# A change to a kernel

A Trainium2 kernel in raw Bass. Each change is traced through the code before it is run; then its result is given, and at the end why.

## The inputs

The reference program's inputs, by name, type and shape:

~~~text
x: float32 [2, 1024, 256]
ctx_1024: float32 [2, 77, 256]
fside_1x16xSxS2_0: float32 [1, 16, 1024, 77]
mask_Bx1x1xS2_ff0: float32 [2, 1, 1, 77]
L0_attn_Wq: float32 [256, 256]
L0_attn_Wk: float32 [256, 256]
L0_attn_Wv: float32 [256, 256]
L0_attn_Wff: float32 [256, 256]
L0_attn_bff: float32 [256]
L0_xattn_Wq: float32 [256, 1024]
L0_xattn_Wk: float32 [256, 1024]
L0_xattn_Wv: float32 [256, 1024]
L0_xattn_Wo: float32 [1024, 256]
L0_xattn_bo: float32 [256]
L0_ffn_ln_g: float32 [256]
L0_ffn_ln_b: float32 [256]
L0_ffn_attn_w: float32 [256, 256]
L0_ffn_attn_b: float32 [256]
L0_ffn_gate_w: float32 [256, 8]
L0_ffn_w1: float32 [8, 256, 1024]
L0_ffn_b1: float32 [8, 1024]
L0_ffn_w2: float32 [8, 1024, 256]
L0_ffn_b2: float32 [8, 256]
L0_ffn_next_w: float32 [256, 256]
L0_ffn_next_b: float32 [256]
L1_attn_adj_rows: int32 [32768]
L1_attn_adj_cols: int32 [32768]
L1_attn_adj_vals: float32 [32768]
L1_attn_wq: float32 [256, 64]
L1_attn_wk: float32 [256, 64]
L1_attn_wv_w: float32 [256, 256]
L1_attn_wv_b: float32 [256]
L1_attn_qkv_w: float32 [256, 1536]
L1_attn_out_w: float32 [512, 256]
L1_attn_out_b: float32 [256]
L1_attn_conv_w: float32 [8, 1, 33, 1]
L1_xattn_Wq: float32 [256, 1024]
L1_xattn_Wk: float32 [256, 1024]
L1_xattn_Wv: float32 [256, 1024]
L1_xattn_Wo: float32 [1024, 256]
L1_ffn_Wg: float32 [8, 256, 256]
L1_ffn_Wu: float32 [8, 256, 256]
L1_ffn_Wd: float32 [8, 256, 256]
L1_ffn_Wr: float32 [256, 8]
L1_ffn_temperature: float32 [1]
~~~

## The kernel

This version passes the check below. Parts that the changes do not touch are left out, as marked.

~~~python
import math
from contextlib import ExitStack
import numpy as np
import concourse.bass as bass
from concourse import mybir
F32 = mybir.dt.float32
F32R = mybir.dt.float32r
BF16 = mybir.dt.bfloat16
I32 = mybir.dt.int32
ALU = mybir.AluOpType
ACT = mybir.ActivationFunctionType
AX = mybir.AxisListType.X
class Signal:
    def __init__(self, sem, raised=0):
        self.sem, self.raised, self.base, self.step = sem, raised, raised, 1
    def up(self):
        self.raised += self.step
        return self.sem, self.step
    def take(self, step):
        self.base, self.step = self.raised, step
# ... lines 21 to 27 left out
    def wait_ge(self, signal, n):
        self.wait_value(signal, signal.base + n * signal.step)
# ... lines 30 to 33 left out
    def step(self, ins, signal=None):
        signal = signal or self.order
        ins.then_inc(*signal.up())
        self.wait_ge(signal, signal.count)
# ... lines 38 to 45 left out
        orders = [self.lasting() for _ in range(5)]
        self.pe, self.dve, self.act, self.pool, self.sp = [
            Engine(e, o) for e, o in zip((nc.tensor, nc.vector, nc.scalar, nc.gpsimd, nc.sync), orders)]
        self.orders = orders
        self.ends, self.stages, self.begin = [], 0, self.lasting()
    def lasting(self, step=1):
        return self.idle.pop(0).take(step)
    def semaphore_for(self, step=1):
# ... lines 54 to 56 left out
    def signals(self, n, step=1):
        return [self.semaphore_for(step) for _ in range(n)]
# ... lines 59 to 81 left out
    def sb(self, c, name, shape, dt=F32):
        self.places[name] = self.nc.sbuf_base
        return c.enter_context(self.nc.sbuf_tensor(name, shape, dt))
    def over(self, name, first, skip, shape, dt=F32R):
        return self.nc.alloc_sbuf_tensor_at(name, shape, dt, offset=self.places[first] + skip)
def mm(pe, o, l, r, first=True, last=True):
    return pe.e.matmul(o, l, r, start=first, stop=last, skip_group_check=True)
def tt(v, o, a, b, op):
    return v.e.tensor_tensor(o, a, b, op)
def ts(v, o, a, s1, s2, op0, op1):
    if op1 is None:
        return v.e.tensor_scalar(o, a, s1, None, op0)
    return v.e.tensor_scalar(o, a, s1, s2, op0, op1)
def sst(v, o, a, s, b, op0, op1):
    return v.e.scalar_tensor_tensor(out=o, in0=a, scalar=s, in1=b, op0=op0, op1=op1)
# ... lines 97 to 104 left out
    for job in jobs:
# ... lines 106 to 112 left out
        self.K = K
        nc, sb = K.nc, K.sb
# ... lines 115 to 169 left out
        ins = ts(v, self.PL[:, 2:3], self.PL[:, 0:1], 64.0, None, ALU.is_lt, None)
# ... lines 171 to 175 left out
        ins = ts(v, self.PL[:, 2:3], self.PL[:, 2:3], 2.0 ** 100, None, ALU.mult, None)
# ... lines 177 to 194 left out
        ins = ts(v, self.GP[:, 1:2], self.PL[:, 0:1], -log4, 95 * log4, ALU.mult, ALU.add)
# ... lines 196 to 258 left out
    def send(self, g, n=1, lots=4):
        for _ in range(n):
            k = self.sent
            if k < 256 and k // 64 < lots:
                self.sent += 1
                g.wait_ge(self.ready_dve, k // 64 + 1)
                g.wait_ge(self.zero_out, 17)
                if k:
                    g.wait_ge(self.added[(k - 1) % 2], (k - 1) // 2 + 1)
                g.e.indirect_dma_start(self.adj, bass.IndirectOffsetOnAxis(ap=self.IXE[:, k:k + 1], axis=0),
                                       self.EE[:, k:k + 1], None,
                                       compute_op=ALU.add).then_inc(*self.added[k % 2].up())
# ... lines 271 to 273 left out
def halves(ap):
    return ap.rearrange("p (c n) -> p c n", c=2)
# ... lines 276 to 287 left out
    SA = K.SA
    for i in range(16):
        before(i)
        ins = v.e.bn_stats(SA[:, i, 0:6], K.X[:, i, :])
    v.step(ins)
    for i in range(16):
        ins = v.e.bn_aggr(SA[:, i, 6:8], SA[:, i, 0:6])
# ... lines 295 to 302 left out
def stage_a(K, block):
    A, X, XT, ident, bank = K.A, K.X, K.XT, K.ident, K.bank
    pe, v, s, g, sp = K.pe, K.dve, K.act, K.pool, K.sp
    c = ExitStack()
    sb = K.sb
# ... lines 308 to 313 left out
    QS = [sb(c, f"a_QS{i}", [128, 2, 1024], F32R) for i in range(3)]
    KS = [sb(c, f"a_KS{i}", [128, 2, 1024], F32R) for i in range(3)]
    HL = K.HL
# ... lines 317 to 319 left out
    WL = [PB[NP - 2 + i][:, 0, :].rearrange("p (k n) -> p k n", k=2) for i in range(2)]
    WP = [sb(c, f"a_{n}", [128, 2, 256]) for n in ("WQ", "WK")]
    WV = sb(c, "a_WV", [128, 2, 256])
# ... lines 323 to 339 left out
    xt_pe, xt_act, prep_pe, prep_act, prep_dve, prepv_pe, prepv_act = K.signals(7)
    smax_pe, smax_dve, mrow_dve, mrow_pe, mt_act, st_pe, st_act, pv_pe = K.signals(8)
    cx_in, ct_pe, ct_act = K.landing(), K.semaphore_for(), K.semaphore_for()
    ou_act, sel_pe, rb_dve, rq_dve, out_pe, out_dve, var_dve, sd_act, norm_done, xn_pe, xn_act = K.signals(11)
# ... lines 344 to 387 left out
        step = 4
# ... lines 389 to 442 left out
    jobs = list(schedule())
    nth = numbered(jobs)
    place, couples, singles = {("edges",): 7}, 0, 0
    for job in jobs:
        if job[0] in ("s", "out") or job[:3] == ("prep", 0, 0) or job == ("scale", 15):
# ... lines 448 to 451 left out
        elif job[0] in ("st", "xt", "prep", "prep_v", "turn", "ctx", "m") or job[0] == "sums":
# ... lines 453 to 455 left out
    for job in jobs:
# ... lines 457 to 468 left out
        for job in jobs:
# ... lines 470 to 582 left out
    def vector(_):
# ... lines 584 to 593 left out
        for job in jobs:
# ... lines 595 to 630 left out
            elif kind == "scale" and a[0] == 15:
# ... lines 632 to 634 left out
                for h in range(2):
                    cols = slice(256 * h, 256 * h + 256)
# ... lines 637 to 658 left out
    def stack(q, k, part):
# ... lines 660 to 664 left out
        S, parts = ((QS, (0, 1, 0)), (KS, (2, 2, 3)))[part % 2]
# ... lines 666 to 668 left out
    def scalar(_):
        s.wait_ge(eps_pool, 1)
        for job in jobs:
# ... lines 672 to 681 left out
            elif kind == "prep":
                b, gi, half, which = a
                cols = slice(half * 512, half * 512 + 512)
# ... lines 685 to 732 left out
            elif kind == "root":
                r, = a
                s.wait_ge(var_dve, r + 1)
                s.e.activation(K.SA[:, ROOTS[r], 9], K.SA[:, ROOTS[r], 7], ACT.Sqrt,
                               bias=K.epsc[:, 0:1]).then_inc(*sd_act.up())
    def gpsimd(_):
        g.step(g.e.memset(ident[:, :], 0.0))
        g.step(g.e.affine_select(out=ident[:, :], in_=ident[:, :], compare_op=ALU.not_equal, fill=1.0, base=0,
                                 pattern=[[-1, 128]], channel_multiplier=1), ident_pool)
# ... lines 742 to 748 left out
        g.step(g.e.affine_select(out=sel[:, :].rearrange("p (a b) -> p a b", a=4),
                                 in_=sel[:, :].rearrange("p (a b) -> p a b", a=4),
                                 compare_op=ALU.not_equal, fill=1.0, base=-16, pattern=[[-32, 4], [0, 32]],
                                 channel_multiplier=1), sel_pool)
        for job in jobs:
# ... lines 754 to 791 left out
        for job in jobs:
# ... lines 793 to 848 left out
class Weights:
    def __init__(self, K, WQ, WK, WV=None, WO=None):
        self.WQ, self.WK, self.WV, self.WO = WQ, WK, WV, WO
        self.wq_in, self.wk_in, self.wv_in, self.wo_in = [K.lasting(16) for _ in range(4)]
    def load(self, sp, A, which, name):
        if which in "qk":
            W, landed = (self.WQ, self.wq_in) if which == "q" else (self.WK, self.wk_in)
            for k in range(2):
                dma(sp, W[k], A[name][128 * k:128 * k + 128, :]).then_inc(*landed.up())
        else:
            W, landed = (self.WV, self.wv_in) if which == "v" else (self.WO, self.wo_in)
            dma(sp, W, A[name].rearrange("(c p) n -> p c n", p=128)).then_inc(*landed.up())
def stage_ctx(K, block, pre, scale, W, gate=None):
    A, X, XT, CT, bank = K.A, K.X, K.XT, K.CT, K.bank
    pe, v, s, g, sp = K.pe, K.dve, K.act, K.pool, K.sp
# ... lines 864 to 866 left out
    def sb(c, name, shape, area=None):
        if first:
            return K.sb(c, name, shape)
        area = area or ROOM
        size = 4 * math.prod(shape[1:])
        area[1] += -(-size // 32) * 32
        return K.over(name, area[0], area[1] - -(-size // 32) * 32, shape, F32)
# ... lines 874 to 903 left out
    wo_pe, y_dve, yb_dve, bm_pool, xt_pe, xt_act, xl_dve, var_dve, sd_act = K.signals(9)
# ... lines 905 to 983 left out
    jobs = list(schedule())
    nth = numbered(jobs)
    place, n = {}, 0
    for job in jobs:
        if job[0] in ("k", "wt", "vt"):
# ... lines 989 to 1004 left out
        for job in jobs:
# ... lines 1006 to 1119 left out
    def vector(_):
        K.behind(v)
        for job in jobs:
# ... lines 1123 to 1201 left out
            elif kind == "xt" and first:
                i, = a
                cols = slice(128 * i, 128 * i + 128)
# ... lines 1205 to 1218 left out
        for job in jobs:
# ... lines 1220 to 1290 left out
        for job in jobs:
# ... lines 1292 to 1305 left out
    def sync(_):
        def bias(*tiles):
# ... lines 1308 to 1319 left out
        for job in jobs:
# ... lines 1321 to 1343 left out
def stage_c(K, block):
    A, X, XT, ident, bank = K.A, K.X, K.XT, K.ident, K.bank
    pe, v, s, g, sp = K.pe, K.dve, K.act, K.pool, K.sp
    E = K.edges
    c = ExitStack()
    sb = K.sb
# ... lines 1350 to 1370 left out
    XH = [K.coarse[:, k, :] for k in range(2)]
# ... lines 1372 to 1384 left out
    wo_pe, wo_dve, var_dve, sd_act, norm_done, stat_dve, xt_pe, xt_act = K.signals(8)
    W = 32
# ... lines 1387 to 1514 left out
    jobs = list(schedule())
# ... lines 1516 to 1523 left out
    def tensor(_):
# ... lines 1525 to 1529 left out
        def product(w, P, bk, src):
            b = P // 8
            pe.wait_ge(ws_dve, 2 * P + 2 - w)
            if b:
                pe.wait_ge(fine_in, 2 if P > 8 else 1)
            fine = WVF if P > 8 else WOF
            high, low = WS[w]
            parts = [(W, part, k) for k in range(2) for W, part in (
# ... lines 1538 to 1541 left out
        for job in jobs:
            kind, *a = job
            if kind == "prep_k":
                P, half = a
# ... lines 1546 to 1549 left out
                product(1, P, bk, src).then_inc(*k_pe.up())
# ... lines 1551 to 1560 left out
            elif kind == "s":
                w, j = a
                P = w // 2
                kh, qt = divmod(j, 4)
                pe.wait_ge(qh_act, w + 1)
                pe.wait_ge(kh_act, 2 * P + kh + 1)
# ... lines 1567 to 1579 left out
            elif kind == "st":
                w, kt = a
                P, t = w // 2, 8 * w + kt
                bk = 2 + 2 * (t % 2)
                cols = slice(kt * 128, kt * 128 + 128)
                pe.wait_ge(ql_dve, w + 1)
                pe.wait_ge(kl_dve, 2 * P + kt // 4 + 1)
# ... lines 1587 to 1661 left out
    def vector(_):
        K.behind(v)
        for job in jobs:
            kind, *a = job
            if kind == "fine":
                P, w = a
                v.wait_ge(ws_act, 2 * P + 2 - w)
# ... lines 1669 to 1671 left out
            elif kind == "prep_k":
                P, half = a
                cols = slice(half * 512, half * 512 + 512)
                v.wait_ge(kh_act, nth[job])
                tt(v, KL[P % 2][:, cols], bank(prep_bank(P, True)), KH[P % 2][:, cols].bitcast(F32), ALU.subtract).then_inc(*kl_dve.up())
            elif kind == "prep_q":
                w, = a
                v.wait_ge(qh_act, w + 1)
                tt(v, QL[w % 3][:, :], bank(prep_bank(w // 2, False)), QH[w % 3][:, :].bitcast(F32), ALU.subtract).then_inc(*ql_dve.up())
# ... lines 1681 to 1725 left out
            elif kind == "out":
# ... lines 1727 to 1733 left out
                if t >= 7:
                    ins.then_inc(*var_dve.up())
            elif kind == "root":
                r, = a
                v.wait_ge(sd_act, r + 1)
                v.step(v.e.reciprocal(K.SA[:, ROOTS[r], 8], K.SA[:, ROOTS[r], 9]))
            elif kind == "norm":
# ... lines 1741 to 1743 left out
                v.step(v.e.bn_stats(K.SA[:, t, 0:6], X[:, t, :]))
                v.e.bn_aggr(K.SA[:, t, 6:8], K.SA[:, t, 0:6]).then_inc(*stat_dve.up())
    def scalar(_):
        K.behind(s)
        for job in jobs:
            kind, *a = job
            if kind == "coarse":
                P, w = a
                if P and w:
                    s.wait_ge(k_pe, 2 * P)
                elif P:
                    s.wait_ge(q_pe, 2 * P)
                if P % 8 == 1:
                    s.wait_ge(v_pe, 16 * (P // 8 + 1))
                for k in range(2):
                    ins = s.e.copy(WS[w][0][:, k, :], weight(w, P, k))
                ins.then_inc(*ws_act.up())
            elif kind == "prep_k":
                P, half = a
                cols = slice(half * 512, half * 512 + 512)
                s.wait_ge(k_pe, nth[job])
                if P > 1:
                    s.wait_ge(st_pe, 16 * (P - 1))
                s.e.copy(KH[P % 2][:, cols], bank(prep_bank(P, True))).then_inc(*kh_act.up())
            elif kind == "prep_q":
# ... lines 1769 to 1772 left out
                s.e.copy(QH[w % 3][:, :], bank(prep_bank(w // 2, False))).then_inc(*qh_act.up())
# ... lines 1774 to 1782 left out
            elif kind == "turn_ou":
                w, = a
                b, u = divmod(w, 16)
                p, qh = divmod(u, 2)
# ... lines 1787 to 1791 left out
                s.e.copy(OT[:, p, qh * 512:qh * 512 + 512], bank(6)).then_inc(*ou_act.up())
            elif kind == "sum" and not direct(a[0]):
# ... lines 1794 to 1797 left out
                s.e.copy(SR[:, :], bank(7)).then_inc(*sr_act.up())
            elif kind == "turn_x":
# ... lines 1800 to 1805 left out
                s.e.copy(halves(K.LS[:, kt % 4, :]), halves(bank(x_bank(b, kt))[:, 0:256])).then_inc(*xv_act.up())
            elif kind == "prep_v":
# ... lines 1808 to 1811 left out
                s.e.copy(VV[:, kt, 0:512], bank(2 + 2 * (kt % 2))).then_inc(*v_act.up())
            elif kind == "root":
                r, = a
                s.wait_ge(var_dve, r + 1)
                s.e.activation(K.SA[:, ROOTS[r], 9], K.SA[:, ROOTS[r], 7], ACT.Sqrt,
                               bias=K.epsc[:, 0:1]).then_inc(*sd_act.up())
            elif kind == "turn":
                t, = a
                s.wait_ge(xt_pe, t + 1)
                s.e.copy(XT[:, :, t * 128:t * 128 + 128], halves(bank(turn_bank(t))[:, 0:256])).then_inc(*xt_act.up())
    def gpsimd(_):
# ... lines 1823 to 1826 left out
        for job in jobs:
            kind, *a = job
            if kind == "send":
                E.send(g, a[0])
# ... lines 1831 to 1836 left out
            elif kind == "scale":
                w, = a
                b, u = divmod(w, 16)
                p, qh = divmod(u, 2)
# ... lines 1841 to 1847 left out
    def sync(_):
        K.behind(sp)
        for job in jobs:
# ... lines 1851 to 1887 left out
            elif kind == "recip":
# ... lines 1889 to 1894 left out
                for h in range(2):
                    dma(sp, RB[w % 2][64 * h:64 * h + 64, :],
                        rdram[64 * h:64 * h + 64, :].rearrange("p k -> (p k)").rearrange("(o n) -> o n", o=1).broadcast_to(
# ... lines 1898 to 1900 left out
def row(K, name, n=256):
    return K.A[name].rearrange("(o d) -> o d", o=1).broadcast_to([128, n])
class Consts:
    def __init__(self, K):
        self.CR = K.over("f_CR", "LS", 0, [84, 128], F32)
        self.AW = K.over("f_AW", "LS", 512, [128, 2, 256], F32)
        self.cr_in, self.aw_in = K.lasting(16), K.lasting(16)
    def load(self, sp, A):
        for place, name in ((slice(0, 64), "L0_ffn_b1"), (slice(64, 80), "L0_ffn_b2")):
            dma(sp, self.CR[place, :], A[name].rearrange("e (f p) -> (e f) p", p=128)).then_inc(*self.cr_in.up())
        for place, name in ((slice(80, 82), "L0_ffn_ln_g"), (slice(82, 84), "L0_ffn_ln_b")):
            dma(sp, self.CR[place, :], A[name].rearrange("(f p) -> f p", p=128)).then_inc(*self.cr_in.up())
        dma(sp, self.AW[:, :, :], A["L0_ffn_attn_w"].rearrange("(c p) n -> p c n", p=128)).then_inc(*self.aw_in.up())
def stage_f(K, block):
    A, X, XT, bank = K.A, K.X, K.XT, K.bank
# ... lines 1916 to 1929 stand in the diff
    CR, AW = K.consts.CR, K.consts.AW
    cr_in, aw_in = K.consts.cr_in, K.consts.aw_in
    rows_in, nw_in, ahead_in = [K.landing() for _ in range(3)]
# ... lines 1933 to 1944 stand in the diff
        for i in range(20):
            if i < 16:
                yield "turn", i
            if 2 <= i < 18:
# ... lines 1949 to 1975 stand in the diff
        pe.e.transpose(bank(0)[:, 0:84], CR[:, :], K.ident[0:84, 0:84]).then_inc(*cc_pe.up())
        for job in jobs:
            kind, *a = job
            if kind == "turn":
                i, = a
                pe.wait_ge(n_dve, i + 1)
# ... lines 1982 to 1984 left out
            elif kind == "a":
                t, = a
                bk = 4 + t % 2
                pe.wait_ge(nt_act, 2 * (t + 1))
                pe.wait_ge(aw_in, 1)
                if t > 1:
                    pe.wait_ge(a_dve, t - 1)
                mm(pe, bank(bk)[:, 0:256], XT[:, 0, 128 * t:128 * t + 128], AW[:, 0, :], True, False)
# ... lines 1993 to 2042 stand in the diff
    def vector(_):
        K.behind(v)
        def norm(i):
            if i > 3:
                v.wait_ge(nt_pe, i - 3)
            standard(K, v, i, TN[:, i % 4, :]).then_inc(*n_dve.up())
        def normed(n):
            standard(K, v, tiles[n], X[:, tiles[n], :]).then_inc(*x_dve.up())
        v.wait_ge(sd_act, 1)
        v.step(v.e.reciprocal(SA[:, :, 8], SA[:, :, 9]))
# ... lines 2053 to 2055 left out
        v.e.tensor_copy(CC[:, :], bank(0)[:, 0:84]).then_inc(*cc_dve.up())
        norm(3)
        for job in jobs:
            kind, *a = job
            if kind == "a":
                t, = a
                v.wait_ge(a_pe, t + 1)
# ... lines 2063 to 2084 stand in the diff
                if r:
# ... lines 2086 to 2117 stand in the diff
        v.wait_ge(xt_act, 16)
        for m in range(2):
            ins = landmarks(m, 6, 8)
        ins.then_inc(*xl_dve.up())
    def landmarks(m, first, last):
        a, b = 8 * m + first, 8 * m + last
        return v.e.tensor_reduce(K.ahead.XL[:, :, 8 * a:8 * b],
                                 XT[:, :, 128 * a:128 * b].rearrange("p c (m l) -> p c m l", l=16), AX, ALU.add)
    def scalar(_):
        K.behind(s)
        s.e.activation(SA[:, :, 9], SA[:, :, 7], ACT.Sqrt, bias=K.epsc[:, 0:1]).then_inc(*sd_act.up())
        s.wait_ge(cc_dve, 1)
        for job in jobs:
            kind, *a = job
            if kind == "turn":
                i, = a
                s.wait_ge(nt_pe, i + 1)
                for k in range(2):
                    s.e.activation(XT[:, k, i * 128:i * 128 + 128], bank(2 + i % 2)[:, 128 * k:128 * k + 128], ACT.Identity,
                                   bias=CC[:, 82 + k:83 + k], scale=CC[:, 80 + k:81 + k]).then_inc(*nt_act.up())
# ... lines 2138 to 2157 stand in the diff
                s.wait_ge(var_dve, r + 1)
                s.e.activation(by_half[:, :, es, 9], by_half[:, :, es, 7], ACT.Sqrt, bias=K.epsc[:, 0:1]).then_inc(*root_act.up())
            elif kind == "xt":
                n, = a
                i = tiles[n]
                s.wait_ge(xt_pe, n + 1)
# ... lines 2164 to 2170 stand in the diff
            dma(sp, W, A[name].rearrange("(c p) n -> p c n", p=128)).then_inc(*landed.up())
        dma(sp, AB[:, :], row(K, "L0_ffn_attn_b")).then_inc(*rows_in.up())
# ... lines 2173 to 2180 stand in the diff
            if e == 3:
                K.ahead.load(sp, A, ahead_in)
    K.run(block, tensor, vector, scalar, gpsimd, sync)
    c.close()
class Ahead:
    def __init__(self, K, c):
        sb = K.sb
# ... lines 2188 to 2195 left out
        self.K = K
    def load(self, sp, A, landed):
        for name, W in (("L1_attn_qkv_w", self.WA[:, :, :]), ("L1_attn_wv_w", self.WVW[:, :, :]),
                        ("L1_attn_out_w", self.WOUT[:, :, :]), ("L1_attn_wq", self.WQK[:, :, 0:64]),
                        ("L1_attn_wk", self.WQK[:, :, 64:128])):
            dma(sp, W, A[name].rearrange("(c p) n -> p c n", p=128)).then_inc(*landed.up())
# ... lines 2202 to 2204 left out
def stage_d(K, block, W1, tiles):
    A, X, XT, bank = K.A, K.X, K.XT, K.bank
    pe, v, s, g, sp = K.pe, K.dve, K.act, K.pool, K.sp
    adj = K.edges.adj
# ... lines 2209 to 2212 left out
    sb = K.sb
    VV = sb(c, "d_VV", [128, 8, 512])
    EN = sb(c, "d_EN", [128, 16, 256])
# ... lines 2216 to 2224 left out
    M = {n: sb(c2, "d_" + n, [128, 4, 64]) for n in ("AT", "z", "zT", "xzT", "t", "I4", "W3", "W2")}
# ... lines 2226 to 2234 left out
    WQ, WK, WV, WO = tiles
# ... lines 2236 to 2242 left out
    wt_pe, wt_act, wt_dve, l_pe, l_act, lb_dve, fill_pool, i4_dve, bo_pool = K.signals(9)
    a2_pe, a2s_dve, a2e_act, a2_dve, col_pe, rm_dve, rmt_pe, inv_dve, sc_pe, sc_dve, at_pe, at_dve, z0_dve = K.signals(13)
    xz_pe, xzT_pe, xzT_act, t7_dve, p15_pe, t15_dve, p13_pe, t13_dve, z_pe, zT_pe, z_dve, zT_act = K.signals(12)
    v_pe, v_act, m_pe, m_act, b_pe, b_dve = K.signals(6)
    r3_pe, m3_dve, e3_act, r3_dve, t3_pe, t3_act, w3_pe, w3_dve = K.signals(8)
    r1_pe, s1_dve, e1_act, p1_dve, t1_pe, a1_act, w2_pe, w2_dve = K.signals(8)
    o_pe, o_act, o_dve, e_pe, eb_dve, en_dve, en_pool, et_pe, et_act = K.signals(9)
    q_pe, q_act, adj_pe, ar_dve, x2_dve = K.signals(5)
    mx_dve, mxt_pe, neg_dve, bc_pe, bc_dve, ex_act, tot_pe, al_dve = K.signals(8)
# ... lines 2252 to 2330 left out
    jobs = list(schedule())
    nth = numbered(jobs)
    place, n = {}, 4
    for job in jobs:
        if job[0] in ("wt", "v", "m", "b", "s3", "t3", "w3", "s1", "t1", "o"):
# ... lines 2336 to 2338 left out
        elif job[0] in ("e", "et", "qk", "adj"):
# ... lines 2340 to 2344 left out
    def tensor(_):
# ... lines 2346 to 2350 left out
        def product(o, left, right, done):
            for p in range(4):
                for h in range(2):
                    rows = slice(64 * h, 64 * h + 64)
                    ins = mm(pe, o[rows, p, :], left[rows, p, :], right[rows, p, :])
            ins.then_inc(*done.up())
        for job in jobs:
# ... lines 2358 to 2510 left out
            elif kind == "o":
# ... lines 2512 to 2526 left out
                ins.then_inc(*o_pe.up())
                free[bk] = [(o_dve if p % 2 else o_act, nth[job] // 2 if p % 2 else (nth[job] + 1) // 2)]
            elif kind == "e":
# ... lines 2530 to 2533 left out
                pe.wait_ge(o_dve, 2 * (i // 4 + 1))
# ... lines 2535 to 2567 left out
    def vector(_):
# ... lines 2569 to 2571 left out
        for h in range(2):
            rows = slice(64 * h, 64 * h + 64)
            v.e.tensor_copy(M["I4"][rows, :, :],
                            K.ident[rows, 64 * h:64 * h + 64].unsqueeze(1).broadcast_to([64, 4, 64])).then_inc(*i4_dve.up())
        for job in jobs:
# ... lines 2577 to 2677 left out
                v.e.tensor_copy(M["W2"][:, :, :], low(2)).then_inc(*w2_dve.up())
# ... lines 2679 to 2716 left out
        for job in jobs:
# ... lines 2718 to 2815 left out
class Gate:
    def __init__(self, K, EN, VB, al):
        self.K, self.EN, self.VB, self.al, self.SG = K, EN, VB, al, K.LS
        self.NM = K.stt[:, 0, 0:4]
    def signals(self):
        K = self.K
        self.sig_act, self.sq_act, self.dif_dve, self.mul_dve, self.mul_pool, self.mix_dve, self.mix_stat = K.signals(7)
        self.sd_act, self.rs_dve, self.x_act, self.x_dve, self.xt_pe, self.xt_act = K.signals(6)
    def mixed(self, engine, i):
        engine.wait_ge(self.mul_pool if i % 2 else self.mul_dve, i // 2 + 1)
    def vector(self, n):
        v, EN, X, SA, al = self.K.dve, self.EN, self.K.X, self.K.SA, self.al
# ... lines 2828 to 2847 left out
    def roots_dve(self, r):
        v, SA = self.K.dve, self.K.SA
# ... lines 2850 to 2865 left out
    def roots_act(self, r):
        s, SA = self.K.act, self.K.SA
# ... lines 2868 to 2871 left out
        s, X = self.K.act, self.K.X
# ... lines 2873 to 2892 left out
class Experts:
    def __init__(self, K, tiles):
        WQ, WK, WV, WO = [t[:, :, :].rearrange("p a n -> p (a n)") for t in tiles]
# ... lines 2896 to 2915 left out
def stage_h(K, block, out):
    A, X, XT, SA, bank = K.A, K.X, K.XT, K.SA, K.bank
    pe, v, s, g, sp = K.pe, K.dve, K.act, K.pool, K.sp
    Q = K.experts
    c = ExitStack()
    sb = K.sb
    WH = sb(c, "h_WH", [128, 8, 3, 2, 256], F32R)
    WL = sb(c, "h_WL", [128, 8, 3, 2, 256], F32R)
    XH = [sb(c, f"h_XH{i}", [128, 2, 512], F32R) for i in range(2)]
    XLo = [sb(c, f"h_XL{i}", [128, 2, 512], F32R) for i in range(2)]
    HH = [sb(c, f"h_HH{i}", [128, 2, 512], F32R) for i in range(2)]
    HL = [sb(c, f"h_HL{i}", [128, 2, 512], F32R) for i in range(2)]
# ... lines 2928 to 2936 left out
    up_pe, silu_act, pr_dve, hh_act, hl_dve, down_pe, acc_dve = K.signals(7)
    var_dve, sd_act, nm_dve, x_dve, x_act = K.signals(5)
# ... lines 2939 to 2971 left out
    jobs = list(schedule())
# ... lines 2973 to 2975 left out
    def tensor(_):
        K.behind(pe)
        for job in jobs:
# ... lines 2979 to 2981 left out
            elif kind == "up":
                n, = a
                tb, e = divmod(n, 8)
                for i in range(2):
                    for w in range(2):
# ... lines 2987 to 2991 left out
                        parts = [(W, x, k) for k in range(2) for W, x in ((WH, XH), (WL, XH), (WH, XLo))]
# ... lines 2993 to 2995 left out
            elif kind == "down":
# ... lines 2997 to 3000 left out
                for i in range(4):
# ... lines 3002 to 3005 left out
                    parts = [(h, W, k) for k in range(2) for h, W in ((HH, WH), (HH, WL), (HL, WH))]
# ... lines 3007 to 3044 left out
        for job in jobs:
# ... lines 3046 to 3110 left out
    def scalar(_):
        K.behind(s)
        for job in jobs:
# ... lines 3114 to 3141 left out
            elif kind == "norm":
# ... lines 3143 to 3145 left out
                s.e.activation(SA[:, tiles.start:tiles.stop, 9], SA[:, tiles.start:tiles.stop, 7], ACT.Sqrt,
                               bias=K.epsc[:, 0:1]).then_inc(*sd_act.up())
# ... lines 3148 to 3155 left out
        g.step(g.e.affine_select(out=LT[:, :, :], in_=LT[:, :, :], compare_op=ALU.is_ge, fill=1.0, base=0, pattern=[[-1, 8], [1, 8]],
                          channel_multiplier=0), lt_pool)
# ... lines 3158 to 3171 left out
def build(nc, A, out):
    with ExitStack() as ctx:
        K = Kernel(nc, ctx, A)
        PS = ctx.enter_context(nc.psum_tensor("PS", [128, 4096], F32))
        K.bank = lambda i, n=1: PS[:, 512 * i:512 * (i + n)]
        K.X = K.sb(ctx, "X", [128, 16, 256])
        K.XT = K.sb(ctx, "XT", [128, 2, 2048])
        K.ident = K.sb(ctx, "ident", [128, 128])
        K.epsc = K.sb(ctx, "epsc", [128, 1])
        K.onesf = K.sb(ctx, "onesf", [128, 128])
        K.ZB = K.sb(ctx, "ZB", [128, 256])
        K.stt = K.sb(ctx, "stt", [128, 4, 16])
        K.LS = K.sb(ctx, "LS", [128, 4, 256])
        K.SA = K.sb(ctx, "SA", [128, 16, 10])
        K.CT = K.sb(ctx, "CT", [128, 2, 154])
        K.EE = K.sb(ctx, "e_EE", [128, 256])
        K.IXE = K.sb(ctx, "e_IX", [128, 256], I32)
        parts = ExitStack()
        K.HL = [K.sb(parts, f"a_{n}", [128, 1024], F32R) for n in ("QH", "QL", "KH", "KL")]
        QH, QL, KH, KL = [t[:, :].bitcast(F32) for t in K.HL]
        K.W0 = Weights(K, (QH, QL), (KH, KL))
        ectx = ExitStack()
        K.edges = Edges(K, ectx)
        with nc.Block() as block:
# ... lines 3196 to 3209 left out
            WQ, WK, WV = [K.sb(last, "g_" + n, [128, 2, 1024]) for n in ("WQ", "WK", "WV")]
            WO = K.sb(last, "g_WO", [128, 8, 256])
            W1 = Weights(K, (WQ[:, 0, :], WQ[:, 1, :]), (WK[:, 0, :], WK[:, 1, :]), WV[:, :, :], WO[:, :, :])
# ... lines 3213 to 3224 left out
def kernel(**inputs):
# ... lines 3226 to 3229 left out
    for name in inputs:
        if name in _UNUSED:
            continue
        if name == "L1_attn_conv_w":
# ... lines 3234 to 3239 left out
            A["conv_toeplitz"] = nc.dram_tensor("in_conv", a.shape, F32, kind="ExternalInput").ap()
# ... lines 3241 to 3249 left out
        A[key] = nc.dram_tensor(f"in_{key}", a.shape, mybir.dt.from_np(a.dtype), kind="ExternalInput").ap()
# ... lines 3251 to 3254 left out
~~~

## The check

Each version is built for the chip and then run in the instruction-level simulator with its race detector on. The run must end, and the outputs must be finite and agree with the reference within bounds. A version can fail by a data race, a semaphore race, a deadlock, NaN or inf, wrong values, a read of memory that it has not written, or a refusal by the build. The simulator fills memory that was never written with NaN and refuses most reads of bytes that still belong to an earlier tile.

## Change 1, to the kernel above

~~~diff
--- before.py
+++ after.py
@@ -1916,14 +1916,24 @@
     pe, v, s, g, sp = K.pe, K.dve, K.act, K.pool, K.sp
     c = ExitStack()
     sb = K.sb
-    GT = sb(c, "f_GT", [128, 2, 2048])
-    NW = sb(c, "f_NW", [128, 2, 256])
+    GH = sb(c, "f_GH", [128, 2, 2048], F32R)
+    GL = sb(c, "f_GL", [128, 2, 2048], F32R)
     AB = sb(c, "f_AB", [128, 256])
     NBB = sb(c, "f_NB", [128, 256])
     W1 = [sb(c, f"f_W1{i}", [128, 2, 1024]) for i in range(2)]
     W2 = [sb(c, f"f_W2{i}", [128, 8, 256]) for i in range(2)]
-    HT = [sb(c, f"f_HT{i}", [128, 8, 256]) for i in range(2)]
-    YT = [sb(c, f"f_YT{i}", [128, 2, 256]) for i in range(2)]
+    W1L = [K.over(f"f_W1L{i}", f"f_W1{i}", 0, [128, 2, 1024]) for i in range(2)]
+    W2L = [K.over(f"f_W2L{i}", f"f_W2{i}", 0, [128, 8, 256]) for i in range(2)]
+    W1H = [K.over(f"f_W1H{i}", "a_QH", 8192 * i, [128, 2, 1024]) for i in range(2)]
+    W2H = [K.over(f"f_W2H{i}", "a_QH", 16384 + 8192 * i, [128, 8, 256]) for i in range(2)]
+    NW = sb(c, "f_NW", [128, 2, 256])
+    NWL = K.over("f_NWL", "f_NW", 0, [128, 2, 256])
+    NWH = sb(c, "f_NWH", [128, 2, 256], F32R)
+    HT = [sb(c, f"f_HT{i}", [128, 2, 256]) for i in range(4)]
+    HTL = [K.over(f"f_HTL{i}", f"f_HT{i}", 0, [128, 2, 256]) for i in range(4)]
+    HTH = [sb(c, f"f_HTH{i}", [128, 2, 256], F32R) for i in range(4)]
+    YTH = [sb(c, f"f_YTH{i}", [128, 2, 256], F32R) for i in range(2)]
+    YTL = [sb(c, f"f_YTL{i}", [128, 2, 256], F32R) for i in range(2)]
     TN = sb(c, "f_TN", [128, 4, 256])
     TM = sb(c, "f_TM", [128, 4, 256])
     CC = sb(c, "f_CC", [128, 84])
@@ -1933,12 +1943,14 @@
     w1_in = [K.landing() for _ in range(2)]
     w2_in = [K.landing() for _ in range(2)]
     cc_pe, cc_dve, sd_act, n_dve, nt_pe, nt_act = K.signals(6)
-    a_pe, a_dve, at_dve, gt_pe, gt_act = K.signals(5)
-    h_pe, h_act, y_pe, y_dve, o_pe, o_dve, gelu_act, sum_dve = K.signals(8)
+    a_pe, a_dve, at_pool, gt_pe, gt_act, gl_dve = K.signals(6)
+    w1h_act, w1l_dve, w2h_act, w2l_pool, nwh_act, nwl_dve = K.signals(6)
+    h_pe, h_act, hh_act, hl_dve, y_pe, yh_dve, yl_dve, o_pe, o_dve, gelu_act, sum_dve = K.signals(11)
     var_dve, root_act, x_dve, xt_pe, xt_act, xl_dve = K.signals(6)
-    gt_pair = [GT[:, k, :].rearrange("p (m t) -> p m t", m=2) for k in range(2)]
+    gt_pair = [[G[:, k, :].rearrange("p (m t) -> p m t", m=2) for k in range(2)] for G in (GH, GL)]
     SA = K.SA
     by_half = SA[:, :, :].rearrange("p (m e) n -> p m e n", m=2)
+    x_pair = X[:, :, :].rearrange("p (m e) d -> p m e d", m=2)
     tiles = [e + 8 * m for e in range(8) for m in range(2)]
     LATE = (slice(0, 6), slice(6, 8))
     def schedule():
@@ -1949,27 +1961,38 @@
                 yield "a", i - 2
             if i >= 4:
                 yield "turn_g", i - 4
-        for e in range(8):
-            n = 0
-            for f in range(8):
-                yield "h", e, f
-                if e == 7:
-                    yield "xt", f
-            for d in range(2):
-                yield "y", e, d
-                if e == 7:
-                    yield "xt", 8 + 2 * d
-                    yield "xt", 9 + 2 * d
-            if e == 6:
+            if i in (8, 12):
+                yield "split1", 0, i // 4 - 2
+            if i == 16:
+                yield "split_n",
+        for P in range(34):
+            e, p = divmod(P, 4)
+            if P < 32:
+                yield "h", P
+                if p < 2:
+                    yield "split2", e, p
+                elif e < 7:
+                    yield "split1", e + 1, p - 2
+            if P == 32:
+                yield "marks", 0
+            if P >= 2:
+                yield "y", P - 2
+            if P == 33:
+                yield "marks", 1
+            if p == 2 and e:
+                yield "o", e - 1
+            if P == 26:
                 yield "root", 0
-            for m in range(2):
-                yield "o", e, m
+            if 29 <= P < 33:
+                for n in range(3):
+                    yield "xt", 3 * (P - 29) + n
+        yield "o", 7
         yield "root", 1
         for n in range(12, 16):
             yield "xt", n
     jobs = list(schedule())
     def xt_bank(n):
-        return 7 if n < 12 else (7, 0, 1, 2)[n - 12]
+        return (0, 1)[n % 2] if n > 13 else 7 if n < 3 else (3, 4)[n % 2]
     def tensor(_):
         K.behind(pe)
         pe.wait_ge(cr_in, 4)
@@ -1993,50 +2016,58 @@
                 mm(pe, bank(bk)[:, 0:256], XT[:, 1, 128 * t:128 * t + 128], AW[:, 1, :], False, True).then_inc(*a_pe.up())
             elif kind == "turn_g":
                 t, = a
-                pe.wait_ge(at_dve, t + 1)
+                pe.wait_ge(at_pool, t + 1)
                 if t > 1:
-                    pe.wait_ge(gt_act, t - 1)
+                    pe.wait_ge(gl_dve, t - 1)
                 transposed(K, pe, TM, t % 4, 6 + t % 2, gt_pe)
             elif kind == "h":
-                e, f = a
-                bk = f % 3
-                n = 8 * e + f
-                pe.wait_ge(w1_in[e % 2], e // 2 + 1)
-                pe.wait_ge(gt_act, 16)
+                P, = a
+                e, p = divmod(P, 4)
+                pe.wait_ge(w1l_dve, 2 * e + p // 2 + 1)
+                pe.wait_ge(gl_dve, 16)
                 pe.wait_ge(cc_dve, 1)
-                if f > 2:
-                    pe.wait_ge(h_act, n - 2)
-                elif e:
-                    pe.wait_ge(h_act, 8 * (e - 1) + (6 + f if f < 2 else 5) + 1)
-                for k in range(2):
-                    ins = mm(pe, bank(bk)[:, 0:256].rearrange("p (m t) -> p m t", m=2), W1[e % 2][:, k, 128 * f:128 * f + 128],
-                             gt_pair[k][:, :, 128 * e:128 * e + 128], k == 0, k == 1)
-                ins.then_inc(*h_pe.up())
+                for f in (2 * p, 2 * p + 1):
+                    n = 8 * e + f
+                    if n > 2:
+                        pe.wait_ge(h_act, n - 2)
+                    parts = [(W, G, k) for k in range(2) for W, G in ((W1H, 0), (W1L, 0), (W1H, 1))]
+                    for q, (W, G, k) in enumerate(parts):
+                        ins = mm(pe, bank(n % 3)[:, 0:256].rearrange("p (m t) -> p m t", m=2),
+                                 W[e % 2][:, k, 128 * f:128 * f + 128], gt_pair[G][k][:, :, 128 * e:128 * e + 128], q == 0, q == 5)
+                    ins.then_inc(*h_pe.up())
             elif kind == "y":
-                e, d = a
-                pe.wait_ge(w2_in[e % 2], e // 2 + 1)
-                if e:
-                    pe.wait_ge(y_dve, 2 * e - 1 + d)
-                for f in range(8):
-                    pe.wait_ge(h_act, 8 * e + f + 1)
-                    ins = mm(pe, bank(3 + d)[:, 0:256], W2[e % 2][:, f, 128 * d:128 * d + 128], HT[e % 2][:, f, :], f == 0, f == 7)
+                P, = a
+                e, p = divmod(P, 4)
+                pe.wait_ge(w2l_pool, 2 * e + p // 2 + 1)
+                pe.wait_ge(hl_dve, P + 1)
+                if e > 1:
+                    pe.wait_ge(yl_dve, 2 * (e - 1))
+                for d in range(2):
+                    parts = [(W, h, j) for j in range(2) for W, h in ((W2H, HTH), (W2L, HTH), (W2H, HTL))]
+                    for q, (W, h, j) in enumerate(parts):
+                        ins = mm(pe, bank(3 + d + 2 * (e % 2))[:, 0:256], W[e % 2][:, 2 * p + j, 128 * d:128 * d + 128],
+                                 h[P % 4][:, j, :], p == 0 and q == 0, p == 3 and q == 5)
                 ins.then_inc(*y_pe.up())
             elif kind == "o":
-                e, m = a
-                pe.wait_ge(y_dve, 2 * (e + 1))
-                pe.wait_ge(nw_in, 1)
+                e, = a
+                pe.wait_ge(yl_dve, 2 * (e + 1))
+                pe.wait_ge(nwl_dve, 1)
                 if e:
-                    pe.wait_ge(o_dve, 2 * e - 1 + m)
-                for k in range(2):
-                    ins = mm(pe, bank(5 + m)[:, 0:256], YT[e % 2][:, k, 128 * m:128 * m + 128], NW[:, k, :], k == 0, k == 1)
+                    pe.wait_ge(o_dve, e)
+                for m in range(2):
+                    parts = [(y, N, k) for k in range(2) for y, N in ((YTH, NWH), (YTH, NWL), (YTL, NWH))]
+                    for q, (y, N, k) in enumerate(parts):
+                        ins = mm(pe, bank(7)[:, 256 * m:256 * m + 256], y[e % 2][:, k, 128 * m:128 * m + 128], N[:, k, :],
+                                 q == 0, q == 5)
                 ins.then_inc(*o_pe.up())
             elif kind == "xt":
                 n, = a
                 pe.wait_ge(x_dve, n + 1)
-                if n < 13:
-                    pe.wait_ge(gt_act, 16)
-                    if n:
-                        pe.wait_ge(xt_act, n)
+                if n < 14:
+                    pe.wait_ge(yl_dve, 14)
+                    pe.wait_ge(o_dve, 6)
+                    if n > 1:
+                        pe.wait_ge(xt_act, n - 1)
                 else:
                     pe.wait_ge(h_act, 64)
                 transposed(K, pe, X, tiles[n], xt_bank(n), xt_pe)
@@ -2063,22 +2094,46 @@
                 if t > 3:
                     v.wait_ge(gt_pe, t - 3)
                 tt(v, TM[:, t % 4, :], bank(4 + t % 2)[:, 0:256], X[:, t, :], ALU.add).then_inc(*a_dve.up())
-                v.wait_ge(a_dve, t + 1)
-                v.wait_ge(rows_in, 2)
-                tt(v, TM[:, t % 4, :], TM[:, t % 4, :], AB[:, :], ALU.add).then_inc(*at_dve.up())
                 if t + 4 < 16:
                     norm(t + 4)
+            elif kind == "turn_g":
+                t, = a
+                v.wait_ge(gt_act, t + 1)
+                tt(v, GL[:, :, t * 128:t * 128 + 128], halves(bank(6 + t % 2)[:, 0:256]),
+                   GH[:, :, t * 128:t * 128 + 128].bitcast(F32), ALU.subtract).then_inc(*gl_dve.up())
+            elif kind == "split1":
+                e, i = a
+                cols = slice(512 * i, 512 * i + 512)
+                v.wait_ge(w1h_act, 2 * e + i + 1)
+                tt(v, W1L[e % 2][:, :, cols], W1[e % 2][:, :, cols], W1H[e % 2][:, :, cols].bitcast(F32),
+                   ALU.subtract).then_inc(*w1l_dve.up())
+            elif kind == "split_n":
+                v.wait_ge(nwh_act, 1)
+                tt(v, NWL[:, :, :], NW[:, :, :], NWH[:, :, :].bitcast(F32), ALU.subtract).then_inc(*nwl_dve.up())
+            elif kind == "h":
+                P, = a
+                v.wait_ge(hh_act, P + 1)
+                tt(v, HTL[P % 4][:, :, :], HT[P % 4][:, :, :], HTH[P % 4][:, :, :].bitcast(F32),
+                   ALU.subtract).then_inc(*hl_dve.up())
             elif kind == "y":
-                e, d = a
-                v.wait_ge(y_pe, 2 * e + d + 1)
-                if e > 1:
-                    v.wait_ge(o_pe, 2 * (e - 1))
-                ts(v, YT[e % 2][:, d, :], bank(3 + d)[:, 0:256], CC[:, 64 + 2 * e + d:65 + 2 * e + d], None, ALU.add,
-                   None).then_inc(*y_dve.up())
-                if e == 7 and d == 0:
-                    for m in range(2):
-                        v.wait_ge(xt_act, 10)
-                        landmarks(m, 0, 5)
+                P, = a
+                e, p = divmod(P, 4)
+                if p == 3:
+                    v.wait_ge(y_pe, P + 1)
+                    if e > 1:
+                        v.wait_ge(o_pe, e - 1)
+                    for d in range(2):
+                        by, bias = bank(3 + d + 2 * (e % 2))[:, 0:256], CC[:, 64 + 2 * e + d:65 + 2 * e + d]
+                        ts(v, YTH[e % 2][:, d, :], by, bias, None, ALU.add, None).then_inc(*yh_dve.up())
+                    for d in range(2):
+                        by, bias = bank(3 + d + 2 * (e % 2))[:, 0:256], CC[:, 64 + 2 * e + d:65 + 2 * e + d]
+                        v.wait_ge(yh_dve, 2 * e + d + 1)
+                        sst(v, YTL[e % 2][:, d, :], by, bias, YTH[e % 2][:, d, :].bitcast(F32), ALU.add,
+                            ALU.subtract).then_inc(*yl_dve.up())
+            elif kind == "marks":
+                m, = a
+                v.wait_ge(xt_act, 10)
+                landmarks(m, 0, 5)
             elif kind == "root":
                 r, = a
                 es = LATE[r]
@@ -2086,32 +2141,31 @@
                     v.step(v.e.bn_aggr(SA[:, 15, 6:8], SA[:, 15, 0:6]), var_dve)
                 v.wait_ge(root_act, r + 1)
                 v.step(v.e.reciprocal(by_half[:, :, es, 8], by_half[:, :, es, 9]))
-                for n in range(12 if r else 0, 16 if r else 6):
+                for n in range(12 if r else 0, 16 if r else 3):
                     normed(n)
-            elif kind == "h":
-                e, f = a
-                if e == 7 and f < 6:
-                    normed(6 + f)
+            elif kind == "xt":
+                n, = a
+                if n < 9:
+                    normed(3 + n)
             elif kind == "o":
-                e, m = a
-                i = e + 8 * m
-                n = 2 * e + m
-                tm = TM[:, i % 4, :]
-                v.wait_ge(o_pe, n + 1)
+                e, = a
+                pair = TM[:, 2 * (e % 2):2 * (e % 2) + 2, :]
+                v.wait_ge(o_pe, e + 1)
                 v.wait_ge(gt_pe, 16)
-                if m:
-                    v.wait_ge(sum_dve, n)
-                elif e > 3:
-                    v.wait_ge(sum_dve, 2 * (e - 3))
-                tt(v, tm, bank(5 + m)[:, 0:256], NBB[:, :], ALU.add).then_inc(*o_dve.up())
-                v.wait_ge(gelu_act, n + 1)
-                tt(v, X[:, i, :], X[:, i, :], tm, ALU.add).then_inc(*sum_dve.up())
-                v.wait_ge(sum_dve, n + 1)
-                v.step(v.e.bn_stats(SA[:, i, 0:6], X[:, i, :]))
-                if n < 15:
-                    ins = v.e.bn_aggr(SA[:, i, 6:8], SA[:, i, 0:6])
-                    if n == 11:
-                        ins.then_inc(*var_dve.up())
+                if e > 1:
+                    v.wait_ge(sum_dve, e - 1)
+                tt(v, pair, halves(bank(7)), NBB[:, :].unsqueeze(1).broadcast_to([128, 2, 256]), ALU.add).then_inc(*o_dve.up())
+                v.wait_ge(gelu_act, e + 1)
+                tt(v, x_pair[:, :, e, :], x_pair[:, :, e, :], pair, ALU.add).then_inc(*sum_dve.up())
+                v.wait_ge(sum_dve, e + 1)
+                for i in (e, e + 8):
+                    ins = v.e.bn_stats(SA[:, i, 0:6], X[:, i, :])
+                v.step(ins)
+                for i in (e, e + 8):
+                    if i < 15:
+                        ins = v.e.bn_aggr(SA[:, i, 6:8], SA[:, i, 0:6])
+                if e == 5:
+                    ins.then_inc(*var_dve.up())
         v.wait_ge(xt_act, 12)
         for m in range(2):
             landmarks(m, 5, 6)
@@ -2138,20 +2192,37 @@
             elif kind == "turn_g":
                 t, = a
                 s.wait_ge(gt_pe, t + 1)
-                s.e.copy(GT[:, :, t * 128:t * 128 + 128], halves(bank(6 + t % 2)[:, 0:256])).then_inc(*gt_act.up())
+                s.e.copy(GH[:, :, t * 128:t * 128 + 128], halves(bank(6 + t % 2)[:, 0:256])).then_inc(*gt_act.up())
+            elif kind == "split1":
+                e, i = a
+                cols = slice(512 * i, 512 * i + 512)
+                s.wait_ge(w1_in[e % 2], e // 2 + 1)
+                s.e.copy(W1H[e % 2][:, :, cols], W1[e % 2][:, :, cols]).then_inc(*w1h_act.up())
+            elif kind == "split2":
+                e, i = a
+                fs = slice(4 * i, 4 * i + 4)
+                s.wait_ge(w2_in[e % 2], e // 2 + 1)
+                s.e.copy(W2H[e % 2][:, fs, :], W2[e % 2][:, fs, :]).then_inc(*w2h_act.up())
+            elif kind == "split_n":
+                s.wait_ge(nw_in, 1)
+                s.e.copy(NWH[:, :, :], NW[:, :, :]).then_inc(*nwh_act.up())
             elif kind == "h":
-                e, f = a
-                n = 8 * e + f
-                s.wait_ge(h_pe, n + 1)
-                if e > 1:
-                    s.wait_ge(y_pe, 2 * (e - 1))
-                s.e.activation(HT[e % 2][:, f, :], bank(f % 3)[:, 0:256], ACT.Gelu,
-                               bias=CC[:, 8 * e + f:8 * e + f + 1]).then_inc(*h_act.up())
+                P, = a
+                e, p = divmod(P, 4)
+                for j in range(2):
+                    n = 2 * P + j
+                    s.wait_ge(h_pe, n + 1)
+                    if P > 3:
+                        s.wait_ge(y_pe, P - 3)
+                    s.e.activation(HT[P % 4][:, j, :], bank(n % 3)[:, 0:256], ACT.Gelu,
+                                   bias=CC[:, n:n + 1]).then_inc(*h_act.up())
+                s.wait_ge(h_act, 2 * P + 2)
+                s.e.copy(HTH[P % 4][:, :, :], HT[P % 4][:, :, :]).then_inc(*hh_act.up())
             elif kind == "o":
-                e, m = a
-                i = e + 8 * m
-                s.wait_ge(o_dve, 2 * e + m + 1)
-                s.e.activation(TM[:, i % 4, :], TM[:, i % 4, :], ACT.Gelu).then_inc(*gelu_act.up())
+                e, = a
+                pair = TM[:, 2 * (e % 2):2 * (e % 2) + 2, :]
+                s.wait_ge(o_dve, e + 1)
+                s.e.activation(pair, pair, ACT.Gelu).then_inc(*gelu_act.up())
             elif kind == "root":
                 r, = a
                 es = LATE[r]
@@ -2164,7 +2235,23 @@
                 s.e.copy(XT[:, :, i * 128:i * 128 + 128], halves(bank(xt_bank(n))[:, 0:256])).then_inc(*xt_act.up())
     def gpsimd(_):
         K.behind(g)
-        K.edges.send(g, 44)
+        for job in jobs:
+            kind, *a = job
+            if kind == "a":
+                t, = a
+                tm = TM[:, t % 4, :]
+                g.wait_ge(rows_in, 2)
+                g.wait_ge(a_dve, t + 1)
+                tt(g, tm, tm, AB[:, :], ALU.add).then_inc(*at_pool.up())
+                K.edges.send(g, 1)
+            elif kind == "split2":
+                e, i = a
+                fs = slice(4 * i, 4 * i + 4)
+                g.wait_ge(w2h_act, 2 * e + i + 1)
+                tt(g, W2L[e % 2][:, fs, :], W2[e % 2][:, fs, :], W2H[e % 2][:, fs, :].bitcast(F32),
+                   ALU.subtract).then_inc(*w2l_pool.up())
+            elif kind == "y" and a[0] < 28:
+                K.edges.send(g, 1)
     def sync(_):
         K.behind(sp)
         def load(name, W, landed):
@@ -2173,8 +2260,10 @@
         dma(sp, NBB[:, :], row(K, "L0_ffn_next_b")).then_inc(*rows_in.up())
         for e in range(8):
             if e > 1:
-                sp.wait_ge(y_pe, 2 * (e - 1))
+                sp.wait_ge(h_pe, 8 * (e - 1))
             dma(sp, W1[e % 2][:, :, :], A["L0_ffn_w1"][e].rearrange("(c p) n -> p c n", p=128)).then_inc(*w1_in[e % 2].up())
+            if e > 1:
+                sp.wait_ge(y_pe, 4 * (e - 1))
             dma(sp, W2[e % 2][:, :, :], A["L0_ffn_w2"][e].rearrange("(c p) n -> p c n", p=128)).then_inc(*w2_in[e % 2].up())
             if e == 1:
                 load("L0_ffn_next_w", NW[:, :, :], nw_in)
~~~

### Trace

1. Hunks in order.
 - Buffers: `GT` becomes `GH`/`GL`. `W1L`, `W2L`, `NWL` and `HTL` lie over their F32 sources. `W1H`/`W2H` lie at `a_QH`+0..32768. There are new `NWH`, `HTH`, `YTH` and `YTL`.
 - Signals: `at_pool`, `gl_dve`, the split signals, `hh_act`, `hl_dve`, `yh_dve` and `yl_dve` are added.
 - Schedule: pairs `P` 0..33, split jobs, `marks`, one `o` per expert, and `xt` spread over P 29..32. `xt_bank` is new.
 - tensor: h on banks 0-2, y on 3-6, o on 7, xt on 7, 3/4 and 0/1.
 - vector, scalar: the matching halves.
 - gpsimd: `AB` add, `W2L` and sends. sync: W1 waits `h_pe`, W2 waits `y_pe`.

2. Space. The new f tiles sum to 32768 (GH, GL) + 2048 (AB, NBB) + 32768 (W1, W2) + 4096 (NW, NWH) + 16384 (HT, HTH) + 8192 (YT) + 8192 (TN, TM) + 336 = 104784 bytes. The old ones sum to 82256. `Ahead`'s shapes and what is live at `a_QH` during this stage are in omitted lines, so no total and no ownership claim is made. The four `a_` tiles give 16384 bytes; W2H extends 16384 past them, into a region that the printed lines do not settle.

3. Feed-in phase. DVE writes `TM` at `a`. Pool waits `a_dve, t + 1`, adds `AB` and raises `at_pool`, for which PE's turn_g waits. At t=4 DVE waits `gt_pe, 1` before reusing slot 0. Does `NBB` lose its wait? `v.wait_ge(rows_in, 2)` is gone from DVE. Pool now holds `g.wait_ge(rows_in, 2)` before `at_pool`, PE waits `at_pool`, and DVE's `o` waits `o_pe`, so both rows have landed by chain.

4. Bank 6/7 in turn_g has two readers. ACT copies first, and DVE waits `gt_act, t + 1` before reading. PE at t=2 waits `gl_dve, 1`. ACT's t=2 copy needs `gt_pe` 3, hence after DVE's t=0 read. The collision rule for ACT against DVE is met.

5. W1. `split1` (0,0) and (0,1) come at i=8 and 12. Expert e+1 comes at P=4e+2 and 4e+3. h waits `w1l_dve, 2 * e + p // 2 + 1`: P=0 needs 1, P=2 needs 2, P=31 needs 16, and 16 are raised. Reload for e=2 waits `h_pe, 8`, which is all of expert 0. The ACT overwrite of `W1H[0]` follows `w1_in`, so it also follows that. W1 is sound.

6. W2. y at P=0 needs `w2l_pool` 1, raised in slot 0. y 31 needs 16. Reload for e=2 waits `y_pe, 4`, which is the end of expert 0. The Pool operands are all SBUF, so no PSUM rule is touched.

7. h and y. PE n=3 waits `h_act, 1` for bank 0; n=63 waits 61. ACT for P=4 waits `y_pe, 1`, which is y 0, before overwriting `HT[0]` and `HTH[0]`. DVE's in-place `HTL` waits `hh_act`, and PE's y waits `hl_dve, P + 1`. y for e=2 waits `yl_dve, 2`, expert 0's reads of banks 3/4. Does the interleaving clear a partial sum? d=0 and d=1 lie in separate banks, and `start` is set only at p=0, q=0. It does not.

8. o. Both m groups share bank 7. The second `start` clears the bank's bits but leaves its data, as the Trainium skill states, and m=0 is complete by then. The next o waits `o_dve, e`. The DVE/ACT round trip `o_dve`, `gelu_act`, `sum_dve` runs at slot 4e+2 with no circular wait.

9. marks. Could `marks 0` at P=32 deadlock, since xt 9 comes later in that slot? DVE waits `xt_act, 10`. PE's xt 9 needs `x_dve` 10, which is `normed(9)` from DVE's xt 6 at P=31. PE's y 30 needs `hl_dve` 31, from slot 30. ACT's xt 9 needs only `xt_pe`. Nothing there waits for DVE's slot 32, so there is no cycle.

10. xt banks. `return (0, 1)[n % 2] if n > 13 else 7 if n < 3 else (3, 4)[n % 2]` gives:
 - n=0, 1, 2: bank 7, 7, 7
 - n=3, 4, 5: bank 4, 3, 4
 - n=12, 13: bank 3, 4
 - n=14, 15: bank 0, 1

 The reuse wait is `if n > 1: pe.wait_ge(xt_act, n - 1)`, which guarantees copy n-2. For n=4 (bank 3) up to 13 the previous user of the bank is n-2 or earlier, so that suffices. From n=0 to 2, the previous user is n-1.

11. Is n=1 ordered after ACT's copy of n=0 in some other way? PE at n=1 waits `x_dve, 2`, `yl_dve, 14`, `o_dve, 6` and no `xt_act`. `x_dve` 2 comes from root 0 at P=26, where DVE runs `normed` 0..2 with no wait on ACT's xt. `yl_dve` 14 and `o_dve` 6 were already met for n=0. So PE's transpose writes bank 7 columns 0:256 with nothing ordering it after ACT's `s.e.copy(XT[...], halves(bank(xt_bank(n))[:, 0:256]))` of n=0. `transposed`'s body is not printed, but its other callers place reuse waits outside it, and it receives only the signal it raises.

12. n=2 waits `xt_act, 1`, copy 0 only, so it races with copy 1. Then o 6 at P=30 writes bank 7 under `o_dve, 6` and `yl_dve, 14`. PE's preceding h 30 waits at most `h_act, 59`, raised by ACT before xt 0..2 in its queue. Copy 2 is therefore not covered either. The removed line `if n: pe.wait_ge(xt_act, n)` had covered each reuse. The skill says a TensorE write against a ScalarE read of one bank and quadrant collides and is not arbitrated.

13. xt tail: n=14 and 15 use banks 0/1 after `h_act, 64`, which ends the h reads. n=12 waits `xt_act, 11`. These hold.

14. Weighing. Earlier phases show ordered accesses and no deadlock. The bank-7 reuse by xt 0, 1, 2 and o 6 has no ordering edge on any schedule, so the race detector should meet it at P=29. The unseen `a_QH` ownership and space remain lesser doubts. Forecast: a data race in PSUM bank 7 between PE's transpose of n=1 and ACT's copy of n=0.

Verdict before the run: it fails with a data race (chance of passing: 5 in 100).

### Result

The version failed with a data race.

~~~text
PsumBankConflict: PSUM bank conflict (core 0): Activation READ(PS) and the earlier PE WRITE(PS) both use PSUM bank 7, partitions 0-31, and nothing orders them: the earlier instruction is PE instruction #7246 and engine Activation is only synchronized with PE instructions through #7244.
Prior Instruction I-18958 :  PE Matmult out=[dt.float32@PS_set+3712:[[4096, 128], [1, 128]]] in=[dt.float32@ident_set:[[128, 128], [1, 128]], dt.float32@X_set+2176:[[4096, 128], [1, 128]]] start_tensor_calc=True stop_tensor_calc=True is_transpose=True tile_size=(128, 128) tile_position=(0, 0)  update:S[s107]++1
Current Instruction I-19858 : ACT TensorCopy wait:S[s107]>=3 out=[dt.float32@XT_set:[[4096, 128], [2048, 2], [1, 128]]] in=[dt.float32@PS_set+3584:[[4096, 128], [1, 256]]]  update:S[s108]++1
~~~

## Trying a fix

Steps 11 and 12 found this. PE #7246 reads X_set+2176, tile 8's second half, so it is n=1; ACT writes XT_set at offset 0, n=0, and knows PE only through #7244. All three bank-7 reuses named there need copy waits.

~~~diff
--- before.py
+++ after.py
@@ -2053,4 +2053,6 @@
                 pe.wait_ge(yl_dve, 2 * (e + 1))
                 pe.wait_ge(nwl_dve, 1)
+                if e == 6:
+                    pe.wait_ge(xt_act, 3)
                 if e:
                     pe.wait_ge(o_dve, e)
@@ -2067,6 +2069,6 @@
                     pe.wait_ge(yl_dve, 14)
                     pe.wait_ge(o_dve, 6)
-                    if n > 1:
-                        pe.wait_ge(xt_act, n - 1)
+                    if n:
+                        pe.wait_ge(xt_act, n if n < 3 else n - 1)
                 else:
                     pe.wait_ge(h_act, 64)
~~~

Transposes 1 and 2 now follow copies 0 and 1, and `o` 6 follows copy 2. No cycle arises: root 0 normalised tiles 0 to 2 at P=26, and ACT's copies wait only for `xt_pe`. From n=3 the alternating banks keep their distance-two wait. No tile or signal is added. The remaining risk is a later fault that the stopped run had not reached, or the unseen ownership past `a_QH`. Chance of passing: 88 in 100.

The patched version passed the check.

The run confirms that the patch orders all the bank-7 accesses the check met; the patched version was not run on a chip. It cures the fault. No run tested the two hunks apart. In the forecast, "tiles 0 to 2" should read n=0 to 2, since `tiles` makes them tiles 0, 8 and 1.

## Why change 1 failed

Data in a bank that another engine is to read may be overwritten only after that read. A wait for copy n-2 suits two alternating banks, not repeated use of one. Before the change, `if n: pe.wait_ge(xt_act, n)` protected bank 7.

The Trainium skill says a TensorE write against a ScalarE read of one bank and quadrant at the same time raises PSUM_COLLISION. The write can also replace tile 0's columns before the copy, so a chip is exposed to harm.

The trace in hindsight. Step 11 decided it. It rested partly on the unprinted body of `transposed`; the message confirms that no edge was hidden there.

Step 12's further races, n=2 against copy 1 and `o` 6 against copy 2, follow from the code, but the failing run stopped before showing them. The patched version orders both.

Step 8 is off in one place: "runs at slot 4e+2". The schedule yields `"o", e - 1` there, so `o` e runs at slot 4e+6 for e up to 6, for example `o` 6 at P=30, as step 12 has it, and `o` 7 follows the loop.

Steps 10 and 14 are off for n=0. The previous user of bank 7 there is `o` 5, not a transpose n-1, and `pe.wait_ge(o_dve, 6)` orders that reuse.

The doubts about space and `a_QH` in step 2 rested on left-out lines. The patched version keeps those allocations, so the check accepts them.

To carry over. When a change remaps which PSUM banks a job sequence uses, list the bank for each index and recheck that every reuse wait covers the immediately previous user of that bank, including the indices where the mapping switches and other jobs that share the bank.
